# Start credits for semaphores whose first waits were for zero, and a single credit semaphore for the expert output buffers

A Trainium2 kernel in raw Bass, reviewed for correctness before it was run.

## The reference

~~~python
import numpy as np
import jax
import jax.numpy as jnp
def _softmax(x, axis=-1):
    return jax.nn.softmax(x, axis=axis)
def _gelu(x):
    return jax.nn.gelu(x, approximate=True)
def _silu(x):
    return jax.nn.silu(x)
def _sigmoid(x):
    return jax.nn.sigmoid(x)
def _layernorm(x, axis=-1, eps=1e-05):
    m = jnp.mean(x, axis=axis, keepdims=True)
    v = jnp.var(x, axis=axis, keepdims=True)
    return (x - m) / jnp.sqrt(v + eps)
def _scatter_add(tgt, idx, src, axis=0):
    return tgt.at[idx].add(src)
def _segment_sum(src, seg, n):
    return jax.ops.segment_sum(src, seg, n)
kernel_name = 'mk_lm_tower_d1_tok_ids1024_r4_5d1fcb'
def setup_inputs(seed: int=0):
    np.random.seed(seed)
    _w = jnp.asarray
    def _rec_inputs():
        import jax
        import jax.numpy as jnp
        _rk = jax.random.key(seed)
        x = jax.random.randint(jax.random.fold_in(_rk, 1), (16, 128), 0, 31993, jnp.int32)
        return x
    x = _rec_inputs()
    def _L0_tok_setup():
        import jax, jax.numpy as jnp
        import numpy as np
        VOCAB = 8000
        DIM = 256
        BATCH = 4
        SEQ = 512
        key = jax.random.key(seed)
        k_ids, k_emb = jax.random.split(key)
        token_ids = jax.random.randint(k_ids, (BATCH, SEQ), 0, VOCAB, dtype=jnp.int32)
        embedding = jax.random.truncated_normal(k_emb, -3.0, 3.0, (VOCAB, DIM), dtype=jnp.float32)
        return {'token_ids': token_ids, 'embedding': embedding}
    _L0_tok_all = _L0_tok_setup()
    _L0_tok_in = {k: v for k, v in _L0_tok_all.items() if k in ('embedding',)}
    del _L0_tok_all
    def _L0_attn_setup():
        import jax, jax.numpy as jnp
        import numpy as np
        BATCH = 1
        SEQ = 512
        D_MODEL = 256
        D_STATE = 16
        D_CONV = 4
        EXPAND = 2
        D_INNER = EXPAND * D_MODEL
        DT_RANK = (D_MODEL + 15) // 16
        EPS = 1e-05
        key = jax.random.key(seed)
        ks = jax.random.split(key, 8)
        s = lambda k, shape, scale=0.02: jax.random.normal(k, shape, jnp.float32) * scale
        return {'x': jax.random.normal(ks[0], (BATCH, SEQ, D_MODEL), jnp.float32), 'ln_w': jnp.ones((D_MODEL,), jnp.float32), 'ln_b': jnp.zeros((D_MODEL,), jnp.float32), 'W_in': s(ks[1], (2 * D_INNER, D_MODEL)), 'conv_w': s(ks[2], (D_INNER, D_CONV), 0.1), 'conv_b': jnp.zeros((D_INNER,), jnp.float32), 'W_xproj': s(ks[3], (DT_RANK + 2 * D_STATE, D_INNER)), 'W_dt': s(ks[4], (D_INNER, DT_RANK), 0.1), 'b_dt': s(ks[5], (D_INNER,), 0.1), 'A_log': jnp.log(jnp.broadcast_to(jnp.arange(1, D_STATE + 1, dtype=jnp.float32), (D_INNER, D_STATE))), 'Dskip': jnp.ones((D_INNER,), jnp.float32), 'W_out': s(ks[6], (D_MODEL, D_INNER))}
    _L0_attn_all = _L0_attn_setup()
    _L0_attn_in = {k: v for k, v in _L0_attn_all.items() if k in ('ln_w', 'ln_b', 'W_in', 'conv_w', 'conv_b', 'W_xproj', 'W_dt', 'b_dt', 'A_log', 'Dskip', 'W_out')}
    del _L0_attn_all
    def _L0_ffn_setup():
        import jax, jax.numpy as jnp
        import numpy as np
        N_EMBD = 256
        NUM_EXPERTS = 8
        TOP_K = 2
        def new_gelu(x):
            c = jnp.sqrt(2.0 / jnp.pi).astype(x.dtype)
            return 0.5 * x * (1.0 + jnp.tanh(c * (x + 0.044715 * x ** 3)))
        key = jax.random.key(seed)
        ks = jax.random.split(key, 6)
        C, E, H = (N_EMBD, NUM_EXPERTS, 4 * N_EMBD)
        x = jax.random.normal(ks[0], (4, 512, C), dtype=jnp.float32)
        router_w = 0.02 * jax.random.normal(ks[1], (E, C), dtype=jnp.float32)
        w1 = 0.02 * jax.random.normal(ks[2], (E, H, C), dtype=jnp.float32)
        b1 = jnp.zeros((E, H), dtype=jnp.float32)
        w2 = 0.02 * jax.random.normal(ks[3], (E, C, H), dtype=jnp.float32)
        b2 = jnp.zeros((E, C), dtype=jnp.float32)
        return {'x': x, 'router_w': router_w, 'w1': w1, 'b1': b1, 'w2': w2, 'b2': b2}
    _L0_ffn_all = _L0_ffn_setup()
    _L0_ffn_in = {k: v for k, v in _L0_ffn_all.items() if k in ('router_w', 'w1', 'b1', 'w2', 'b2')}
    del _L0_ffn_all
    return {'x': x, 'L0_tok_embedding': _L0_tok_in['embedding'], 'L0_attn_ln_w': _L0_attn_in['ln_w'], 'L0_attn_ln_b': _L0_attn_in['ln_b'], 'L0_attn_W_in': _L0_attn_in['W_in'], 'L0_attn_conv_w': _L0_attn_in['conv_w'], 'L0_attn_conv_b': _L0_attn_in['conv_b'], 'L0_attn_W_xproj': _L0_attn_in['W_xproj'], 'L0_attn_W_dt': _L0_attn_in['W_dt'], 'L0_attn_b_dt': _L0_attn_in['b_dt'], 'L0_attn_A_log': _L0_attn_in['A_log'], 'L0_attn_Dskip': _L0_attn_in['Dskip'], 'L0_attn_W_out': _L0_attn_in['W_out'], 'L0_ffn_router_w': _L0_ffn_in['router_w'], 'L0_ffn_w1': _L0_ffn_in['w1'], 'L0_ffn_b1': _L0_ffn_in['b1'], 'L0_ffn_w2': _L0_ffn_in['w2'], 'L0_ffn_b2': _L0_ffn_in['b2']}
def reference(x, L0_tok_embedding, L0_attn_ln_w, L0_attn_ln_b, L0_attn_W_in, L0_attn_conv_w, L0_attn_conv_b, L0_attn_W_xproj, L0_attn_W_dt, L0_attn_b_dt, L0_attn_A_log, L0_attn_Dskip, L0_attn_W_out, L0_ffn_router_w, L0_ffn_w1, L0_ffn_b1, L0_ffn_w2, L0_ffn_b2):
    import jax
    import jax.numpy as jnp
    def _L0_tok_ref(token_ids, embedding):
        import jax, jax.numpy as jnp
        import numpy as np
        VOCAB = 8000
        DIM = 256
        BATCH = 4
        SEQ = 512
        one_hot = jax.nn.one_hot(token_ids, VOCAB, dtype=embedding.dtype)
        return jnp.einsum('bsv,vd->bsd', one_hot, embedding)
    def _L0_attn_ref(x, ln_w, ln_b, W_in, conv_w, conv_b, W_xproj, W_dt, b_dt, A_log, Dskip, W_out):
        import jax, jax.numpy as jnp
        import numpy as np
        BATCH = 1
        SEQ = 512
        D_MODEL = 256
        D_STATE = 16
        D_CONV = 4
        EXPAND = 2
        D_INNER = EXPAND * D_MODEL
        DT_RANK = (D_MODEL + 15) // 16
        EPS = 1e-05
        residual = x
        mu = x.mean(-1, keepdims=True)
        var = x.var(-1, keepdims=True)
        xn = (x - mu) * jax.lax.rsqrt(var + EPS) * ln_w + ln_b
        xz = jnp.einsum('bld,ed->ble', xn, W_in)
        xc, z = jnp.split(xz, 2, axis=-1)
        L = xc.shape[1]
        xpad = jnp.pad(xc, ((0, 0), (D_CONV - 1, 0), (0, 0)))
        xconv = conv_b
        for k in range(D_CONV):
            xconv = xconv + xpad[:, k:k + L, :] * conv_w[:, k]
        xconv = jax.nn.silu(xconv)
        proj = jnp.einsum('bld,ed->ble', xconv, W_xproj)
        dt, Bm, Cm = jnp.split(proj, [DT_RANK, DT_RANK + D_STATE], axis=-1)
        dt = jax.nn.softplus(jnp.einsum('blr,dr->bld', dt, W_dt) + b_dt)
        A = -jnp.exp(A_log)
        deltaA = jnp.exp(dt[..., None] * A)
        deltaBu = dt[..., None] * Bm[:, :, None, :] * xconv[..., None]
        def combine(c1, c2):
            a1, b1 = c1
            a2, b2 = c2
            return (a2 * a1, a2 * b1 + b2)
        _, h = jax.lax.associative_scan(combine, (deltaA, deltaBu), axis=1)
        y = jnp.einsum('bldn,bln->bld', h, Cm) + xconv * Dskip
        y = y * jax.nn.silu(z)
        out = jnp.einsum('bld,od->blo', y, W_out)
        return out + residual
    def _L0_ffn_ref(x, router_w, w1, b1, w2, b2):
        import jax, jax.numpy as jnp
        import numpy as np
        N_EMBD = 256
        NUM_EXPERTS = 8
        TOP_K = 2
        def new_gelu(x):
            c = jnp.sqrt(2.0 / jnp.pi).astype(x.dtype)
            return 0.5 * x * (1.0 + jnp.tanh(c * (x + 0.044715 * x ** 3)))
        B, T, C = x.shape
        E = router_w.shape[0]
        x_flat = x.reshape(B * T, C)
        router_logits = x_flat @ router_w.T
        router_probs = jax.nn.softmax(router_logits, axis=-1)
        top_k_probs, top_k_idx = jax.lax.top_k(router_probs, TOP_K)
        top_k_probs = top_k_probs / (top_k_probs.sum(axis=-1, keepdims=True) + 1e-08)
        cw = (jax.nn.one_hot(top_k_idx, E, dtype=x.dtype) * top_k_probs[..., None]).sum(axis=1)
        output = jnp.zeros_like(x_flat)
        for e in range(E):
            h = new_gelu(x_flat @ w1[e].T + b1[e])
            out_e = h @ w2[e].T + b2[e]
            output = output + cw[:, e:e + 1] * out_e
        return output.reshape(B, T, C)
    h = _L0_tok_ref(x, L0_tok_embedding)
    h = h + _L0_attn_ref(_layernorm(h, axis=-1), L0_attn_ln_w, L0_attn_ln_b, L0_attn_W_in, L0_attn_conv_w, L0_attn_conv_b, L0_attn_W_xproj, L0_attn_W_dt, L0_attn_b_dt, L0_attn_A_log, L0_attn_Dskip, L0_attn_W_out)
    h = h + _L0_ffn_ref(_layernorm(h, axis=-1), L0_ffn_router_w, L0_ffn_w1, L0_ffn_b1, L0_ffn_w2, L0_ffn_b2)
    return h
_drawn_inputs = setup_inputs
def setup_inputs(seed=0):
    import zlib
    import numpy as np
    out = dict(_drawn_inputs(seed))
    spreads = {'L0_attn_ln_w': (1.0, 0.6),
     'L0_attn_ln_b': (0.0, 0.1),
     'L0_attn_conv_b': (0.0, 0.1),
     'L0_attn_Dskip': (1.0, 0.6),
     'L0_ffn_b1': (0.0, 0.325),
     'L0_ffn_b2': (0.0, 0.1)}
    factors = {'L0_attn_conv_w': 3.041,
     'L0_attn_W_xproj': 8.0,
     'L0_attn_W_dt': 8.0,
     'L0_attn_b_dt': 21.47,
     'L0_attn_A_log': 38.085}
    for name, (base, spread) in spreads.items():
        noise = np.random.default_rng([zlib.crc32(name.encode()), seed]).standard_normal(out[name].shape)
        drawn = base * np.exp(spread * noise) if base else spread * noise
        out[name] = jnp.asarray(drawn.astype(out[name].dtype))
    for name, factor in factors.items():
        out[name] = (out[name] * factor).astype(out[name].dtype)
    return out
~~~

## The kernel before

This version passed the check below.

Parts that the change does not touch are left out, as marked.

~~~python
from contextlib import ExitStack
import concourse.bass as bass
from concourse import mybir
ALU = mybir.AluOpType
ACT = mybir.ActivationFunctionType
F32 = mybir.dt.float32
I32 = mybir.dt.int32
U32 = mybir.dt.uint32
AX_X = mybir.AxisListType.X
class Chain:
    def __init__(self, eng, sem):
        self.eng, self.sem, self.base, self.local = eng, sem, 0, 0
    def then(self, ins):
        ins.then_inc(self.sem, 1)
        self.local += 1
    def settle(self):
        self.eng.wait_ge(self.sem, self.base + self.local)
    def enter(self, turn, per_turn):
        self.start, self.per_turn = self.base + self.local, per_turn
        self.base, self.local = self.start + turn * per_turn, 0
    def leave(self, turns):
        assert self.local == self.per_turn, (self.local, self.per_turn)
        self.base, self.local = self.start + turns * self.per_turn, 0
def tower_kernel(nc, ids, emb_w, ln_w, ln_b, w_in, conv_w, conv_b, w_xp, w_dt, b_dt, a_log, d_skip,
                 w_out, w_router, w1, b1, w2, b2, out):
    P = 128
    VOCAB, C = emb_w.shape
    L, SEQS = ids.shape
    DI = w_out.shape[0]
    NS = a_log.shape[1]
    R = w_dt.shape[0]
    PR = w_xp.shape[1]
    TAPS = conv_w.shape[1]
    E, _, H = w1.shape
    KC, ND, KH = C // P, DI // P, H // P
    GT = 4
    NG = SEQS // GT
    GW = GT * L
    TOPK = 2
    TILES = (TOPK * SEQS * L + E * (P - 1)) // P
    HB = H // 512
    EPS = 1e-5
    A_LOG_MAX = 84.0
    CSL = 4
    ABK = 2
    FB = 4
    assert L == P and PR == R + 2 * NS and TILES % 2 == 1 and ND == CSL == GT
    c_dram = nc.dram_tensor("c_rows", [NG * NS, GW], F32).ap()
    xs_dram = nc.dram_tensor("sorted_in", [TILES * P, C], F32).ap()
    ys_dram = nc.dram_tensor("sorted_out", [TILES * P, C], F32).ap()
    ctx = ExitStack()
    with ctx:
        def sb(name, shape, dt=F32):
            return ctx.enter_context(nc.sbuf_tensor(name, shape, dt))
        def sem(name):
            return ctx.enter_context(nc.semaphore(name))
# ... lines 57 to 60 left out
        iota_k = sb("iota_k", [P, SEQS])
        iota_t = sb("iota_t", [P, TILES])
        h_res = sb("h_res", [P, SEQS, C])
        st1 = sb("st1", [P, SEQS, 6])
# ... lines 65 to 77 left out
        slot_u = sb("slot_u", [P, TOPK, SEQS], U32)
        tile_e = sb("tile_e", [P, TILES], I32)
        router_sb = sb("router_sb", [P, KC, E])
        xt = sb("xt", [P, 2, C])
        xT = sb("xT", [P, 2, KC * P])
        hact = sb("hact", [P, 2, H])
        hT = sb("hT", [P, KH * P])
        yt = sb("yt", [P, 2, C])
        idx8 = sb("idx8", [P, SEQS, 8], U32)
        zero_row = sb("zero_row", [P, C])
        WORDS = 168 * 256
        arena = sb("arena", [P, WORDS])
        at = [0]
        def carve(*shape):
# ... lines 92 to 101 left out
            return v
        xconv = carve(NG, ND, GW)
        zgate = carve(NG, ND, GW)
        dt_sb = carve(NG, ND, GW)
        projT = carve(NG, GW)
        wxp_sb = carve(ND, PR)
        wdt_sb = carve(DI)
# ... lines 109 to 113 left out
        bdt_sb = carve(ND)
        a_sb = carve(ND, NS)
        dskip_sb = carve(ND)
        dtu = carve(ND, GW)
# ... lines 118 to 158 left out
        off_e = carve(E)
        cmp_t = carve(TILES, E)
        tile_f = carve(TILES)
        slot_f = carve(TOPK, SEQS)
        picked = carve(TOPK, SEQS, E)
        at[0] = 0
        rows = carve(TOPK, SEQS, C)
        psum = [ctx.enter_context(nc.psum_tensor(f"bank{b}", [P, 512], F32)) for b in range(8)]
        y_ps, a_ps, b_ps, o_ps = psum[0:ND], psum[4:4 + ABK], psum[6], psum[7]
        ids_in, weights_in, setup_done = sem("ids_in"), sem("weights_in"), sem("setup_done")
        emb_in = [sem(f"emb_in{g}") for g in range(NG)]
        ids_clean, var_ready, std_ready, a_exp, a_ready_neg = (
            sem("ids_clean"), sem("var_ready"), sem("std_ready"), sem("a_exp"), sem("a_neg"))
        xn_ready, xnT_ready, front_ready = sem("xn_ready"), sem("xnT_ready"), sem("front_ready")
        conv_started, conv_done, xconv_ready, zgate_ready = (
            sem("conv_started"), sem("conv_done"), sem("xconv_ready"), sem("zgate_ready"))
        proj_ready, c_stored, step_read, step_logged, dt_ready = (
            sem("proj_ready"), sem("c_stored"), sem("step_read"), sem("step_logged"), sem("dt_ready"))
        c_in = [sem(f"c_in{k}") for k in range(CSL)]
        decay_ready, b_ready, dbu_ready, scan_ready, g_ready, g_used = (
            sem("decay_ready"), sem("b_ready"), sem("dbu_ready"), sem("scan_ready"), sem("g_ready"), sem("g_used"))
        y_ready, yg_ready, mix_ready, h2_ready = sem("y_ready"), sem("yg_ready"), sem("mix_ready"), sem("h2_ready")
        x2_ready, x2_turned, x2T_ready, logits_ready = (
            sem("x2_ready"), sem("x2_turned"), sem("x2T_ready"), sem("logits_ready"))
        shifted, expo_ready, hot_ready, ranks_ready, slots_ready, lists_ready = (
            sem("shifted"), sem("expo_ready"), sem("hot_ready"), sem("ranks_ready"), sem("slots_ready"),
            sem("lists_ready"))
        zero_stored, scattered, mixer_done = sem("zero_stored"), sem("scattered"), sem("mixer_done")
        b_in, experts_ready = sem("bias_in"), sem("experts_ready")
        e_in = [sem(f"expert_in{e}") for e in range(E)]
        x_in = [sem(f"xt_in{k}") for k in range(2)]
        y_out = [sem(f"yt_stored{k}") for k in range(2)]
        xt_turned, xT_ready, up_ready, biased, hact_ready, hid_turned, hT0_ready, hT1_ready, down_ready, yt_ready = (
            sem("xt_turned"), sem("xT_ready"), sem("up_ready"), sem("biased"), sem("hact_ready"), sem("hid_turned"),
            sem("hT0_ready"), sem("hT1_ready"), sem("down_ready"), sem("yt_ready"))
        rows_in = [sem(f"rows_in{g}") for g in range(NG)]
        final_ready, out_stored = sem("final_ready"), sem("out_stored")
        dtu_ready, rows_clear, pool_turns, a_bounded = sem("dtu_ready"), sem("rows_clear"), sem("pool_turns"), sem("a_bounded")
        dve_chain, act_chain, pool_chain = sem("dve_chain"), sem("act_chain"), sem("pool_chain")
        def bc(ap, axis, *shape):
            return ap.unsqueeze(axis).broadcast_to([P, *shape])
        def seqs(ap):
            return ap.rearrange("p (s t) -> p s t", t=L)
        FRONT = KC + 2 * ND + 1 + ND
        T_AT, X_AT, Z_AT, P_AT, D_AT = 0, KC, KC + ND, KC + 2 * ND, KC + 2 * ND + 1
# ... lines 204 to 207 left out
        def _(sp):
            sp.dma_start(id_raw[:, :], ids).then_inc(ids_in, 16)
            loads = [
                (lnw_sb, ln_w.rearrange("(k p) -> p k", p=P)), (lnb_sb, ln_b.rearrange("(k p) -> p k", p=P)),
# ... lines 212 to 220 left out
            ]
            assert len(loads) == 12
            for dst, src in loads:
                sp.dma_start(dst, src, allow_slow_non_contiguous=True).then_inc(weights_in, 16)
            sp.wait_ge(setup_done, 1)
            with sp.Fori(0, TILES) as i:
                sp.dma_start(xs_dram[bass.ts(i, P), :], zero_row[:, :]).then_inc(zero_stored, 16)
            with sp.Fori(0, NG) as g:
                sp.wait_ge(proj_ready, g + 1)
                sp.dma_start(c_dram[bass.ts(g, NS), :], projT[R + NS:PR, g, :]).then_inc(c_stored, 16)
            sp.wait_ge(c_stored, 16 * NG)
            sp.wait_ge(dt_ready, ND * NG)
            def load_c(q, k):
                sp.dma_start(c_bc[:, k, :], c_dram[bass.ds(q, 1), :].broadcast_to([P, GW])).then_inc(c_in[k], 16)
            for k in range(CSL):
                load_c(k, k)
            with sp.Fori(1, NG * NS // CSL) as m:
                for k in range(CSL):
                    q = m * CSL + k
                    sp.wait_ge(g_ready, ND + ND * (q - CSL + 1))
                    load_c(q, k)
            sp.wait_ge(mixer_done, 1)
            sp.dma_start(b1_bc.rearrange("p e h -> p (e h)"),
                         b1.rearrange("(a e) h -> a (e h)", a=1).broadcast_to([P, E * H])).then_inc(b_in, 16)
            sp.dma_start(b2_bc.rearrange("p e c -> p (e c)"),
                         b2.rearrange("(a e) c -> a (e c)", a=1).broadcast_to([P, E * C])).then_inc(b_in, 16)
            for e in range(E):
                sp.dma_start(w1_sb[:, e, :, :], w1[e].rearrange("(k p) h -> p k h", p=P)).then_inc(e_in[e], 16)
                if e < W2_EARLY:
                    sp.dma_start(w2_sb[:, e, :, :], w2[e].rearrange("(k p) c -> p k c", p=P)).then_inc(e_in[e], 16)
            sp.wait_ge(lists_ready, 1)
            sp.wait_ge(scattered, 16 * TOPK * SEQS)
            def load_x(i, k):
                sp.dma_start(xt[:, k, :], xs_dram[bass.ts(i, P), :]).then_inc(x_in[k], 16)
            load_x(0, 0)
            load_x(1, 1)
            for e in range(W2_EARLY, E):
                sp.dma_start(w2_sb[:, e, :, :], w2[e].rearrange("(k p) c -> p k c", p=P)).then_inc(e_in[e], 16)
            sp.wait_ge(b_in, 32)
            for e in range(E):
                sp.wait_ge(e_in[e], 32)
                sp.sem_inc(experts_ready, 1)
            with sp.Fori(0, TILES // 2 - 1) as m:
                for k in range(2):
                    i = 2 * m + 2 + k
                    sp.wait_ge(xt_turned, i - 1)
                    load_x(i, k)
            sp.wait_ge(xt_turned, TILES - 2)
            load_x(TILES - 1, 0)
        @block.gpsimd
        def _(pool):
            chain = Chain(pool, pool_chain)
            nc.gpsimd.memset(zero_row[:, :], 0.0).then_inc(setup_done, 1)
            chain.then(nc.gpsimd.memset(ident[:, :], 0.0))
            chain.then(nc.gpsimd.memset(before[:, :], 1.0))
            chain.then(nc.gpsimd.memset(ones[:, :], 1.0))
            chain.then(nc.gpsimd.iota(iota_e[:, :], [[1, E]], 0, 0, allow_small_or_imprecise_dtypes=True))
            chain.then(nc.gpsimd.iota(iota_k[:, :], [[P, SEQS]], 0, 0, allow_small_or_imprecise_dtypes=True))
            chain.then(nc.gpsimd.iota(iota_t[:, :], [[1, TILES]], 0, 0, allow_small_or_imprecise_dtypes=True))
            chain.settle()
            nc.gpsimd.affine_select(out=ident[:, :], in_=ident[:, :], compare_op=ALU.not_equal, fill=1.0,
                                    base=0, pattern=[[-1, P]], channel_multiplier=1).then_inc(setup_done, 1)
            nc.gpsimd.affine_select(out=before[:, :], in_=before[:, :], compare_op=ALU.is_gt, fill=0.0,
                                    base=0, pattern=[[1, P]], channel_multiplier=-1).then_inc(setup_done, 1)
            pool.wait_ge(ids_clean, 1)
            for i in range(SEQS):
                nc.gpsimd.indirect_dma_start(
                    out=h_res[:, i, :], out_offset=None, in_=emb_w,
                    in_offset=bass.IndirectOffsetOnAxis(ap=id_u[:, i:i + 1], axis=0)).then_inc(emb_in[i // GT], 16)
            with pool.Fori(0, NG) as g:
                chain.enter(g, 3 * ND)
                def past():
                    pool.sem_inc(pool_turns, 1)
                for d in range(ND):
                    k = d % 2
                    pool.wait_ge(step_logged, g * ND + d + 1)
                    past()
                    chain.then(nc.gpsimd.tensor_scalar(sp_t[:, k, :], sp_e[:, k, :], 1.0, -1.0, ALU.add, ALU.add))
# ... lines 299 to 306 left out
                    nc.gpsimd.tensor_tensor(dt_sb[:, g, d, :], sp_t[:, k, :], sp_r[:, k, :],
                                            ALU.add).then_inc(dt_ready, 1)
                chain.leave(NG)
            pool.sem_inc(g_ready, ND)
            with pool.Fori(0, NG * NS // CSL) as m:
                for k in range(CSL):
                    for d in range(ND):
                        u = (m * CSL + k) * ND + d
                        if d == 0:
                            pool.wait_ge(c_in[k], 16 * m + 16)
                        pool.wait_ge(scan_ready, ABK + u + 1)
                        pool.wait_ge(g_used, u + 1)
                        nc.gpsimd.tensor_tensor(g_buf[:, d, :], h_buf[:, d, :], c_bc[:, k, :],
                                                ALU.mult).then_inc(g_ready, 1)
            pool.wait_ge(zero_stored, 16 * TILES)
            pool.wait_ge(slots_ready, 1)
            for j in range(TOPK):
                for i in range(SEQS):
                    nc.gpsimd.indirect_dma_start(
                        out=xs_dram, out_offset=bass.IndirectOffsetOnAxis(ap=slot_u[:, j, i:i + 1], axis=0),
                        in_=x2[:, i, :], in_offset=None).then_inc(scattered, 16)
            def store(i, k):
                pool.wait_ge(yt_ready, i + 1)
                pool.dma_start(ys_dram[bass.ts(i, P), :], yt[:, k, :]).then_inc(y_out[k], 16)
            with pool.Fori(0, TILES // 2) as m:
                store(2 * m, 0)
                store(2 * m + 1, 1)
            store(TILES - 1, 0)
            pool.wait_ge(y_out[0], 16 * (TILES // 2 + 1))
            pool.wait_ge(y_out[1], 16 * (TILES // 2))
            for i in range(SEQS):
                for j in range(TOPK):
                    nc.gpsimd.indirect_dma_start(
                        out=rows[:, j, i, :], out_offset=None, in_=ys_dram,
                        in_offset=bass.IndirectOffsetOnAxis(ap=slot_u[:, j, i:i + 1], axis=0)
                    ).then_inc(rows_in[i // GT], 16)
            for i in range(SEQS):
                pool.wait_ge(final_ready, i + 1)
                pool.dma_start(out[i], h_res[:, i, :]).then_inc(out_stored, 16)
            pool.wait_ge(out_stored, 16 * SEQS)
        @block.scalar
        def _(act):
            chain = Chain(act, act_chain)
            for r in range(2):
                act.wait_ge(var_ready, r + 1)
                nc.scalar.activation(std[:, :], std[:, :], ACT.Sqrt).then_inc(std_ready, 1)
            act.wait_ge(weights_in, 16 * 12)
            act.wait_ge(a_bounded, 1)
            nc.scalar.activation(a_sb, a_sb, ACT.Exp).then_inc(a_exp, 1)
            act.wait_ge(rows_clear, 1)
            with act.Fori(0, NG) as g:
                chain.enter(g, 2 * ND)
                for c in range(KC):
                    act.wait_ge(front_ready, g * FRONT + T_AT + c + 1)
                    nc.scalar.activation(xnT[:, c, :], fbank(T_AT + c)[:, :], ACT.Identity,
                                         bias=lnb_sb[:, c:c + 1], scale=lnw_sb[:, c:c + 1]).then_inc(xnT_ready, 1)
                def conv_start(d):
                    act.wait_ge(xconv_ready, g * ND + max(d - 1, 0))
                    act.wait_ge(front_ready, g * FRONT + X_AT + d + 1)
                    nc.scalar.activation(conv_acc[:, d % 2, :], fbank(X_AT + d)[:, :], ACT.Identity,
                                         bias=convb_sb[:, d:d + 1],
                                         scale=convw_sb[:, d, TAPS - 1:TAPS]).then_inc(conv_started, 1)
                def conv_end(d):
                    act.wait_ge(conv_done, g * ND + d + 1)
                    nc.scalar.activation(xconv[:, g, d, :], conv_acc[:, d % 2, :], ACT.Silu).then_inc(xconv_ready, 1)
                conv_start(0)
                for d in range(1, ND):
                    conv_start(d)
                    conv_end(d - 1)
                conv_end(ND - 1)
                for d in range(ND):
                    act.wait_ge(front_ready, g * FRONT + Z_AT + d + 1)
                    nc.scalar.activation(zgate[:, g, d, :], fbank(Z_AT + d)[:, :], ACT.Silu).then_inc(zgate_ready, 1)
                act.wait_ge(front_ready, g * FRONT + P_AT + 1)
                nc.scalar.activation(projT[0:PR, g, :], fbank(P_AT)[0:PR, :], ACT.Copy).then_inc(proj_ready, 1)
                for d in range(ND):
                    k = d % 2
                    bank = fbank(D_AT + d)
                    act.wait_ge(front_ready, g * FRONT + D_AT + d + 1)
                    act.wait_ge(dt_ready, g * ND + max(d - 1, 0))
                    chain.then(nc.scalar.activation(sp_e[:, k, :], bank[:, :], ACT.Abs, bias=bdt_sb[:, d:d + 1]))
                    nc.scalar.activation(sp_r[:, k, :], bank[:, :], ACT.Relu,
                                         bias=bdt_sb[:, d:d + 1]).then_inc(step_read, 1)
                    chain.settle()
                    chain.then(nc.scalar.activation(sp_e[:, k, :], sp_e[:, k, :], ACT.Exp, scale=-1.0))
                    chain.settle()
                    nc.scalar.activation(dt_sb[:, g, d, :], sp_e[:, k, :], ACT.Ln, bias=1.0).then_inc(step_logged, 1)
                chain.leave(NG)
            act.wait_ge(a_ready_neg, 1)
            act.wait_ge(dt_ready, ND * NG)
            with act.Fori(0, NG) as g:
                with act.Fori(0, NS) as n:
                    for d in range(ND):
                        u = (g * NS + n) * ND + d
                        act.wait_ge(scan_ready, u + 1)
                        nc.scalar.activation(seqs(a_ps[d % ABK][:, :])[:, :, 1:L], seqs(dt_sb[:, g, d, :])[:, :, 1:L],
                                             ACT.Exp, scale=a_sb[:, d, bass.ds(n, 1)]).then_inc(decay_ready, 1)
            act.wait_ge(var_ready, 3)
            nc.scalar.activation(std[:, :], std[:, :], ACT.Sqrt).then_inc(std_ready, 1)
            for i in range(SEQS):
                act.wait_ge(x2_turned, i + 1)
                nc.scalar.activation(x2T[:, i % 2, :], psum[i % 2][:, 0:KC * P], ACT.Copy).then_inc(x2T_ready, 1)
            act.wait_ge(shifted, 1)
            nc.scalar.activation(ex, ex, ACT.Exp).then_inc(expo_ready, 1)
            def up(i, k):
                act.wait_ge(xt_turned, i + 1)
                nc.scalar.activation(xT[:, k, :], psum[6][:, 0:KC * P], ACT.Copy).then_inc(xT_ready, 1)
                for b in range(HB):
                    act.wait_ge(biased, HB * i + b + 1)
                    nc.scalar.activation(hact[:, k, bass.ts(b, 512)], psum[2 * k + b][:, :],
                                         ACT.Gelu_apprx_tanh).then_inc(hact_ready, 1)
            def down(i, k):
                act.wait_ge(hid_turned, 2 * i + 1)
                nc.scalar.activation(hT[:, 0:512], psum[4][:, :], ACT.Copy).then_inc(hT0_ready, 1)
            up(0, 0)
            with act.Fori(0, TILES // 2) as m:
                for k in range(2):
                    up(2 * m + k + 1, 1 - k)
                    down(2 * m + k, k)
            down(TILES - 1, 0)
        @block.vector
        def _(dve):
            chain = Chain(dve, dve_chain)
            dve.wait_ge(ids_in, 16)
            chain.then(nc.vector.tensor_copy(id_f[:, :], id_raw[:, :]))
            chain.settle()
            chain.then(nc.vector.tensor_scalar(id_c[:, :], id_f[:, :], 0.0, float(VOCAB - 1), ALU.max, ALU.min))
            chain.settle()
            nc.vector.tensor_copy(id_u[:, :], id_c[:, :]).then_inc(ids_clean, 1)
            chain.then(nc.vector.tensor_tensor(id_ok[:, :], id_c[:, :], id_f[:, :], ALU.is_equal))
            chain.settle()
            nc.vector.memset(projT, 0.0).then_inc(rows_clear, 1)
            for i in range(SEQS):
                if i % GT == 0:
                    dve.wait_ge(emb_in[i // GT], 16 * GT)
# ... lines 442 to 469 left out
            dve.wait_ge(weights_in, 16 * 12)
            with dve.Fori(0, NG) as g:
                chain.enter(g, GT + (TAPS - 2) * ND)
                for j in range(GT):
# ... lines 474 to 479 left out
                for d in range(ND):
                    dve.wait_ge(conv_started, g * ND + d + 1)
                    x_in_ps, acc = seqs(fbank(X_AT + d)[:, :]), seqs(conv_acc[:, d % 2, :])
                    for back in range(1, TAPS):
                        ins = nc.vector.scalar_tensor_tensor(
                            out=acc[:, :, back:L], in0=x_in_ps[:, :, 0:L - back],
                            scalar=convw_sb[:, d, TAPS - 1 - back:TAPS - back], in1=acc[:, :, back:L],
                            op0=ALU.mult, op1=ALU.add)
                        if back < TAPS - 1:
                            chain.then(ins)
                            chain.settle()
                        else:
                            ins.then_inc(conv_done, 1)
                chain.leave(NG)
            dve.wait_ge(dt_ready, ND * NG)
            for k in range(ABK):
                nc.vector.memset(seqs(a_ps[k][:, :])[:, :, 0:1], 0.0).then_inc(scan_ready, 1)
            with dve.Fori(0, NG) as g:
                chain.enter(g, ND + 2 * GT + GT)
                for d in range(ND):
                    nc.vector.tensor_tensor(dtu[:, d, :], dt_sb[:, g, d, :], xconv[:, g, d, :],
                                            ALU.mult).then_inc(dtu_ready, 1)
                with dve.Fori(0, NS) as n:
                    q = g * NS + n
                    def input_of(d):
                        if d == 0:
                            dve.wait_ge(dtu_ready, g * ND + ND)
                            dve.wait_ge(b_ready, q + 1)
                        nc.vector.tensor_tensor(dbu[:, d, :], dtu[:, d, :], b_ps[:, :],
                                                ALU.mult).then_inc(dbu_ready, 1)
                    def scan_of(d):
                        u = q * ND + d
                        dve.wait_ge(decay_ready, u + 1)
                        dve.wait_ge(dbu_ready, u + 1)
                        dve.wait_ge(g_ready, u + 1)
                        nc.vector.tensor_tensor_scan(h_buf[:, d, :], a_ps[d % ABK][:, :], dbu[:, d, :], 0.0,
                                                     ALU.mult, ALU.add).then_inc(scan_ready, 1)
                    input_of(0)
                    for d in range(1, ND):
                        input_of(d)
                        scan_of(d - 1)
                    scan_of(ND - 1)
                for d in range(ND):
                    dve.wait_ge(y_ready, g * ND + d + 1)
                    chain.then(nc.vector.scalar_tensor_tensor(
# ... lines 525 to 527 left out
                    nc.vector.tensor_tensor(yg[:, d, :], yg[:, d, :], zgate[:, g, d, :],
                                            ALU.mult).then_inc(yg_ready, 1)
                for j in range(GT):
                    i = g * GT + j
# ... lines 532 to 540 left out
                    chain.then(nc.vector.bn_stats(st1[:, i, :], h_res[:, i, :]))
                chain.leave(NG)
            chain.settle()
            dve.sem_inc(mixer_done, 1)
            reciprocal_root(mv3, rstd3, 3)
            for i in range(SEQS):
# ... lines 547 to 551 left out
            for i in range(SEQS):
                chain.then(nc.vector.max(top8[:, i, :], lg[:, i, :]))
            chain.settle()
            nc.vector.tensor_tensor(ex, lg, top8[:, :, 0:1].broadcast_to([P, SEQS, E]),
# ... lines 556 to 604 left out
            chain.then(nc.vector.tensor_tensor(off_e, cum_e, nt_e, ALU.subtract))
            chain.then(nc.vector.tensor_tensor(cmp_t, bc(cum_e, 1, TILES, E), bc(iota_t[:, :], 2, TILES, E), ALU.is_le))
            chain.settle()
            chain.then(nc.vector.tensor_scalar(off_e, off_e, float(P), None, ALU.mult))
# ... lines 609 to 625 left out
            chain.settle()
            dve.sem_inc(lists_ready, 1)
            def up(i, k):
                e = dve.value_load(tile_e[0:1, bass.ds(i, 1)], min_val=0, max_val=E - 1)
                for b in range(HB):
                    dve.wait_ge(up_ready, HB * i + b + 1)
                    nc.vector.tensor_tensor(psum[2 * k + b][:, :], psum[2 * k + b][:, :],
                                            b1_bc[:, bass.ds(e, 1), bass.ts(b, 512)], ALU.add).then_inc(biased, 1)
            def down(i, k):
                e = dve.value_load(tile_e[0:1, bass.ds(i, 1)], min_val=0, max_val=E - 1)
                dve.wait_ge(hid_turned, 2 * i + 2)
                nc.vector.tensor_copy(hT[:, 512:1024], psum[5][:, :]).then_inc(hT1_ready, 1)
                dve.wait_ge(down_ready, i + 1)
                dve.wait_ge(y_out[k], 16 * (i // 2) if isinstance(i, int) else 16 * half[0])
                nc.vector.tensor_tensor(yt[:, k, :], psum[7][:, 0:C], b2_bc[:, bass.ds(e, 1), :],
                                        ALU.add).then_inc(yt_ready, 1)
            half = [0]
            dve.wait_ge(b_in, 32)
            up(0, 0)
            with dve.Fori(0, TILES // 2) as m:
                half[0] = m
                for k in range(2):
                    up(2 * m + k + 1, 1 - k)
                    down(2 * m + k, k)
            down(TILES - 1, 0)
            for i in range(SEQS):
                if i % GT == 0:
                    dve.wait_ge(rows_in[i // GT], 16 * TOPK * GT)
                chain.then(nc.vector.scalar_tensor_tensor(
                    out=h_res[:, i, :], in0=rows[:, 0, i, :], scalar=gate[:, 0, i:i + 1], in1=h_res[:, i, :],
                    op0=ALU.mult, op1=ALU.add))
                chain.settle()
                nc.vector.scalar_tensor_tensor(
                    out=h_res[:, i, :], in0=rows[:, 1, i, :], scalar=gate[:, 1, i:i + 1], in1=h_res[:, i, :],
                    op0=ALU.mult, op1=ALU.add).then_inc(final_ready, 1)
        @block.tensor
        def _(pe):
            def mm(dst, lhsT, rhs, first=True, last=True):
                return nc.tensor.matmul(dst, lhsT, rhs, start=first, stop=last)
            pe.wait_ge(setup_done, 3)
            pe.wait_ge(weights_in, 16 * 12)
            with pe.Fori(0, NG) as g:
                pe.wait_ge(step_read, g * ND)
                pe.wait_ge(xn_ready, g * GT + GT)
                for c in range(KC):
                    for j in range(GT):
                        ins = nc.tensor.transpose(fbank(T_AT + c)[:, bass.ts(j, P)], xn4[:, j, bass.ts(c, P)],
                                                  ident[:, :])
                    ins.then_inc(front_ready, 1)
                pe.wait_ge(xnT_ready, g * KC + KC)
                for d in range(2 * ND):
                    k = X_AT + d
                    last_use = k - FB
                    if last_use >= Z_AT:
                        pe.wait_ge(zgate_ready, g * ND + last_use - Z_AT + 1)
                    elif last_use >= X_AT:
                        pe.wait_ge(conv_done, g * ND + last_use - X_AT + 1)
                    for c in range(KC):
                        ins = mm(fbank(k)[:, :], win_sb[:, c, bass.ts(d, P)], xnT[:, c, :], c == 0, c == KC - 1)
                    ins.then_inc(front_ready, 1)
                pe.wait_ge(xconv_ready, g * ND + ND)
                pe.wait_ge(zgate_ready, g * ND + P_AT - FB - Z_AT + 1)
                for d in range(ND):
                    ins = mm(fbank(P_AT)[0:PR, :], wxp_sb[:, d, :], xconv[:, g, d, :], d == 0, d == ND - 1)
                ins.then_inc(front_ready, 1)
                pe.wait_ge(zgate_ready, g * ND + ND)
                pe.wait_ge(proj_ready, g + 1)
                for d in range(ND):
                    mm(fbank(D_AT + d)[:, :], wdt_sb[0:R, bass.ts(d, P)], projT[0:R, g, :]).then_inc(front_ready, 1)
            pe.sem_inc(g_used, ND)
            pe.wait_ge(dt_ready, ND * NG)
            with pe.Fori(0, NG) as g:
                def b_row(n):
                    pe.wait_ge(dbu_ready, (g * NS + n) * ND)
                    mm(b_ps[:, :], ident[:, R + n:R + n + 1].broadcast_to([P, P]),
                       projT[:, g, :]).then_inc(b_ready, 1)
                def y_add(n):
                    for d in range(ND):
                        if n == 0 and d == 0:
                            pe.wait_ge(yg_ready, g * ND)
                        pe.wait_ge(g_ready, ND + (g * NS + n) * ND + d + 1)
                        mm(y_ps[d][:, :], ident[:, :], g_buf[:, d, :], n == 0, n == NS - 1).then_inc(g_used, 1)
                b_row(0)
                for n in range(1, NS):
                    b_row(n)
                    y_add(n - 1)
                y_add(NS - 1)
                for d in range(ND):
                    pe.wait_ge(g_used, ND + g * NS * ND + (NS - 1) * ND + d + 1)
                    pe.sem_inc(y_ready, 1)
                pe.wait_ge(yg_ready, g * ND + ND)
                for j in range(GT):
                    if j == 2:
                        pe.wait_ge(h2_ready, g * GT + j)
                    for d in range(ND):
                        ins = mm(o_ps[:, (j % 2) * C:(j % 2 + 1) * C], yg[:, d, bass.ts(j, P)], wout_sb[:, d, :],
                                 d == 0, d == ND - 1)
                    if j % 2:
                        ins.then_inc(mix_ready, 1)
            for i in range(SEQS):
                pe.wait_ge(x2_ready, i + 1)
                if i >= 2:
                    pe.wait_ge(x2T_ready, i - 1)
                for c in range(KC):
                    ins = nc.tensor.transpose(psum[i % 2][:, bass.ts(c, P)], x2[:, i, bass.ts(c, P)], ident[:, :])
                ins.then_inc(x2_turned, 1)
                pe.wait_ge(x2T_ready, i + 1)
                for c in range(KC):
                    ins = mm(psum[2][:, bass.ts(i, E)], x2T[:, i % 2, bass.ts(c, P)], router_sb[:, c, :],
                             c == 0, c == KC - 1)
                ins.then_inc(logits_ready, 1)
            pe.wait_ge(hot_ready, 1)
            mm(psum[3][:, 0:SEQS * E], before[:, :], hot.rearrange("p i e -> p (i e)"))
            mm(psum[4][:, 0:SEQS * E], ones[:, :], hot.rearrange("p i e -> p (i e)")).then_inc(ranks_ready, 1)
            pe.wait_ge(lists_ready, 1)
            def up(i, k):
                pe.wait_ge(x_in[k], 16 * (half[0] + 1))
                pe.wait_ge(xT_ready, i)
                for c in range(KC):
                    ins = nc.tensor.transpose(psum[6][:, bass.ts(c, P)], xt[:, k, bass.ts(c, P)], ident[:, :])
                ins.then_inc(xt_turned, 1)
                e = pe.value_load(tile_e[0:1, bass.ds(i, 1)], min_val=0, max_val=E - 1)
                pe.wait_ge(experts_ready, e + 1)
                pe.wait_ge(xT_ready, i + 1)
                for b in range(HB):
                    for c in range(KC):
                        ins = mm(psum[2 * k + b][:, :], xT[:, k, bass.ts(c, P)],
                                 w1_sb[:, bass.ds(e, 1), c, bass.ts(b, 512)], c == 0, c == KC - 1)
                    ins.then_inc(up_ready, 1)
            def down(i, k):
                e = pe.value_load(tile_e[0:1, bass.ds(i, 1)], min_val=0, max_val=E - 1)
                for b in range(2):
                    pe.wait_ge(hact_ready, HB * i + b + 1)
                    pe.wait_ge((hT0_ready, hT1_ready)[b], i)
                    for j in range(4):
                        ins = nc.tensor.transpose(psum[4 + b][:, bass.ts(j, P)], hact[:, k, bass.ts(4 * b + j, P)],
                                                  ident[:, :])
                    ins.then_inc(hid_turned, 1)
                pe.wait_ge(yt_ready, i)
                pe.wait_ge(hT0_ready, i + 1)
                pe.wait_ge(hT1_ready, i + 1)
                for h in range(KH):
                    ins = mm(psum[7][:, 0:C], hT[:, bass.ts(h, P)], w2_sb[:, bass.ds(e, 1), h, :], h == 0, h == KH - 1)
                ins.then_inc(down_ready, 1)
            half = [0]
            up(0, 0)
            with pe.Fori(0, TILES // 2) as m:
                half[0] = m
                up(2 * m + 1, 1)
                down(2 * m, 0)
                half[0] = m + 1
                up(2 * m + 2, 0)
                down(2 * m + 1, 1)
            down(TILES - 1, 0)
def kernel(x, L0_tok_embedding, L0_attn_ln_w, L0_attn_ln_b, L0_attn_W_in, L0_attn_conv_w, L0_attn_conv_b,
           L0_attn_W_xproj, L0_attn_W_dt, L0_attn_b_dt, L0_attn_A_log, L0_attn_Dskip, L0_attn_W_out,
# ... lines 782 to 795 left out
    for name, a in given.items():
        a = _np.ascontiguousarray(a)
        arrays[f"in_{name}"] = a
        args.append(nc.dram_tensor(f"in_{name}", a.shape, _mybir.dt.from_np(a.dtype), kind="ExternalInput").ap())
    seqs, length = x.shape
    shape = (seqs, length, L0_tok_embedding.shape[1])
    args.append(nc.dram_tensor("out", shape, _mybir.dt.float32, kind="ExternalOutput").ap())
# ... lines 803 to 806 left out
~~~

## The change

Several waits in the kernel asked for a count of zero on their first trip. The change gives each such semaphore one increment at the head of the engine that produces it and adds one to every wait on it, so every first wait names a real increment. It also replaces the two store semaphores of the double-buffered `yt` with one store semaphore, waited on by the Pool queue after each store. A credit semaphore, `yt_free`, starts at two and hands buffers back to VectorE.

~~~diff
--- before.py
+++ after.py
@@ -186,9 +186,9 @@
         zero_stored, scattered, mixer_done = sem("zero_stored"), sem("scattered"), sem("mixer_done")
         b_in, experts_ready = sem("bias_in"), sem("experts_ready")
         e_in = [sem(f"expert_in{e}") for e in range(E)]
         x_in = [sem(f"xt_in{k}") for k in range(2)]
-        y_out = [sem(f"yt_stored{k}") for k in range(2)]
+        y_out, yt_free = sem("yt_stored"), sem("yt_free")
         xt_turned, xT_ready, up_ready, biased, hact_ready, hid_turned, hT0_ready, hT1_ready, down_ready, yt_ready = (
             sem("xt_turned"), sem("xT_ready"), sem("up_ready"), sem("biased"), sem("hact_ready"), sem("hid_turned"),
             sem("hT0_ready"), sem("hT1_ready"), sem("down_ready"), sem("yt_ready"))
         rows_in = [sem(f"rows_in{g}") for g in range(NG)]
@@ -228,9 +228,9 @@
             with sp.Fori(0, NG) as g:
                 sp.wait_ge(proj_ready, g + 1)
                 sp.dma_start(c_dram[bass.ts(g, NS), :], projT[R + NS:PR, g, :]).then_inc(c_stored, 16)
             sp.wait_ge(c_stored, 16 * NG)
-            sp.wait_ge(dt_ready, ND * NG)
+            sp.wait_ge(dt_ready, 1 + ND * NG)
             def load_c(q, k):
                 sp.dma_start(c_bc[:, k, :], c_dram[bass.ds(q, 1), :].broadcast_to([P, GW])).then_inc(c_in[k], 16)
             for k in range(CSL):
                 load_c(k, k)
@@ -269,8 +269,10 @@
             load_x(TILES - 1, 0)
         @block.gpsimd
         def _(pool):
             chain = Chain(pool, pool_chain)
+            pool.sem_inc(dt_ready, 1)
+            pool.sem_inc(yt_free, 2)
             nc.gpsimd.memset(zero_row[:, :], 0.0).then_inc(setup_done, 1)
             chain.then(nc.gpsimd.memset(ident[:, :], 0.0))
             chain.then(nc.gpsimd.memset(before[:, :], 1.0))
             chain.then(nc.gpsimd.memset(ones[:, :], 1.0))
@@ -325,16 +327,16 @@
                     nc.gpsimd.indirect_dma_start(
                         out=xs_dram, out_offset=bass.IndirectOffsetOnAxis(ap=slot_u[:, j, i:i + 1], axis=0),
                         in_=x2[:, i, :], in_offset=None).then_inc(scattered, 16)
             def store(i, k):
-                pool.wait_ge(yt_ready, i + 1)
-                pool.dma_start(ys_dram[bass.ts(i, P), :], yt[:, k, :]).then_inc(y_out[k], 16)
+                pool.wait_ge(yt_ready, 1 + i + 1)
+                pool.dma_start(ys_dram[bass.ts(i, P), :], yt[:, k, :]).then_inc(y_out, 16)
+                pool.wait_ge(y_out, 16 * i + 16)
+                pool.sem_inc(yt_free, 1)
             with pool.Fori(0, TILES // 2) as m:
                 store(2 * m, 0)
                 store(2 * m + 1, 1)
             store(TILES - 1, 0)
-            pool.wait_ge(y_out[0], 16 * (TILES // 2 + 1))
-            pool.wait_ge(y_out[1], 16 * (TILES // 2))
             for i in range(SEQS):
                 for j in range(TOPK):
                     nc.gpsimd.indirect_dma_start(
                         out=rows[:, j, i, :], out_offset=None, in_=ys_dram,
@@ -346,8 +348,10 @@
             pool.wait_ge(out_stored, 16 * SEQS)
         @block.scalar
         def _(act):
             chain = Chain(act, act_chain)
+            for started in (xconv_ready, step_read, xT_ready, hT0_ready):
+                act.sem_inc(started, 1)
             for r in range(2):
                 act.wait_ge(var_ready, r + 1)
                 nc.scalar.activation(std[:, :], std[:, :], ACT.Sqrt).then_inc(std_ready, 1)
             act.wait_ge(weights_in, 16 * 12)
@@ -360,9 +364,9 @@
                     act.wait_ge(front_ready, g * FRONT + T_AT + c + 1)
                     nc.scalar.activation(xnT[:, c, :], fbank(T_AT + c)[:, :], ACT.Identity,
                                          bias=lnb_sb[:, c:c + 1], scale=lnw_sb[:, c:c + 1]).then_inc(xnT_ready, 1)
                 def conv_start(d):
-                    act.wait_ge(xconv_ready, g * ND + max(d - 1, 0))
+                    act.wait_ge(xconv_ready, 1 + g * ND + max(d - 1, 0))
                     act.wait_ge(front_ready, g * FRONT + X_AT + d + 1)
                     nc.scalar.activation(conv_acc[:, d % 2, :], fbank(X_AT + d)[:, :], ACT.Identity,
                                          bias=convb_sb[:, d:d + 1],
                                          scale=convw_sb[:, d, TAPS - 1:TAPS]).then_inc(conv_started, 1)
@@ -382,9 +386,9 @@
                 for d in range(ND):
                     k = d % 2
                     bank = fbank(D_AT + d)
                     act.wait_ge(front_ready, g * FRONT + D_AT + d + 1)
-                    act.wait_ge(dt_ready, g * ND + max(d - 1, 0))
+                    act.wait_ge(dt_ready, 1 + g * ND + max(d - 1, 0))
                     chain.then(nc.scalar.activation(sp_e[:, k, :], bank[:, :], ACT.Abs, bias=bdt_sb[:, d:d + 1]))
                     nc.scalar.activation(sp_r[:, k, :], bank[:, :], ACT.Relu,
                                          bias=bdt_sb[:, d:d + 1]).then_inc(step_read, 1)
                     chain.settle()
@@ -392,9 +396,9 @@
                     chain.settle()
                     nc.scalar.activation(dt_sb[:, g, d, :], sp_e[:, k, :], ACT.Ln, bias=1.0).then_inc(step_logged, 1)
                 chain.leave(NG)
             act.wait_ge(a_ready_neg, 1)
-            act.wait_ge(dt_ready, ND * NG)
+            act.wait_ge(dt_ready, 1 + ND * NG)
             with act.Fori(0, NG) as g:
                 with act.Fori(0, NS) as n:
                     for d in range(ND):
                         u = (g * NS + n) * ND + d
@@ -426,8 +430,10 @@
             down(TILES - 1, 0)
         @block.vector
         def _(dve):
             chain = Chain(dve, dve_chain)
+            for started in (dbu_ready, yg_ready, hT1_ready, yt_ready):
+                dve.sem_inc(started, 1)
             dve.wait_ge(ids_in, 16)
             chain.then(nc.vector.tensor_copy(id_f[:, :], id_raw[:, :]))
             chain.settle()
             chain.then(nc.vector.tensor_scalar(id_c[:, :], id_f[:, :], 0.0, float(VOCAB - 1), ALU.max, ALU.min))
@@ -490,9 +496,9 @@
                             chain.settle()
                         else:
                             ins.then_inc(conv_done, 1)
                 chain.leave(NG)
-            dve.wait_ge(dt_ready, ND * NG)
+            dve.wait_ge(dt_ready, 1 + ND * NG)
             for k in range(ABK):
                 nc.vector.memset(seqs(a_ps[k][:, :])[:, :, 0:1], 0.0).then_inc(scan_ready, 1)
             with dve.Fori(0, NG) as g:
                 chain.enter(g, ND + 2 * GT + GT)
@@ -509,9 +515,9 @@
                                                 ALU.mult).then_inc(dbu_ready, 1)
                     def scan_of(d):
                         u = q * ND + d
                         dve.wait_ge(decay_ready, u + 1)
-                        dve.wait_ge(dbu_ready, u + 1)
+                        dve.wait_ge(dbu_ready, 1 + u + 1)
                         dve.wait_ge(g_ready, u + 1)
                         nc.vector.tensor_tensor_scan(h_buf[:, d, :], a_ps[d % ABK][:, :], dbu[:, d, :], 0.0,
                                                      ALU.mult, ALU.add).then_inc(scan_ready, 1)
                     input_of(0)
@@ -635,16 +641,14 @@
                 e = dve.value_load(tile_e[0:1, bass.ds(i, 1)], min_val=0, max_val=E - 1)
                 dve.wait_ge(hid_turned, 2 * i + 2)
                 nc.vector.tensor_copy(hT[:, 512:1024], psum[5][:, :]).then_inc(hT1_ready, 1)
                 dve.wait_ge(down_ready, i + 1)
-                dve.wait_ge(y_out[k], 16 * (i // 2) if isinstance(i, int) else 16 * half[0])
+                dve.wait_ge(yt_free, i + 1)
                 nc.vector.tensor_tensor(yt[:, k, :], psum[7][:, 0:C], b2_bc[:, bass.ds(e, 1), :],
                                         ALU.add).then_inc(yt_ready, 1)
-            half = [0]
             dve.wait_ge(b_in, 32)
             up(0, 0)
             with dve.Fori(0, TILES // 2) as m:
-                half[0] = m
                 for k in range(2):
                     up(2 * m + k + 1, 1 - k)
                     down(2 * m + k, k)
             down(TILES - 1, 0)
@@ -664,9 +668,9 @@
                 return nc.tensor.matmul(dst, lhsT, rhs, start=first, stop=last)
             pe.wait_ge(setup_done, 3)
             pe.wait_ge(weights_in, 16 * 12)
             with pe.Fori(0, NG) as g:
-                pe.wait_ge(step_read, g * ND)
+                pe.wait_ge(step_read, 1 + g * ND)
                 pe.wait_ge(xn_ready, g * GT + GT)
                 for c in range(KC):
                     for j in range(GT):
                         ins = nc.tensor.transpose(fbank(T_AT + c)[:, bass.ts(j, P)], xn4[:, j, bass.ts(c, P)],
@@ -682,9 +686,9 @@
                         pe.wait_ge(conv_done, g * ND + last_use - X_AT + 1)
                     for c in range(KC):
                         ins = mm(fbank(k)[:, :], win_sb[:, c, bass.ts(d, P)], xnT[:, c, :], c == 0, c == KC - 1)
                     ins.then_inc(front_ready, 1)
-                pe.wait_ge(xconv_ready, g * ND + ND)
+                pe.wait_ge(xconv_ready, 1 + g * ND + ND)
                 pe.wait_ge(zgate_ready, g * ND + P_AT - FB - Z_AT + 1)
                 for d in range(ND):
                     ins = mm(fbank(P_AT)[0:PR, :], wxp_sb[:, d, :], xconv[:, g, d, :], d == 0, d == ND - 1)
                 ins.then_inc(front_ready, 1)
@@ -692,18 +696,18 @@
                 pe.wait_ge(proj_ready, g + 1)
                 for d in range(ND):
                     mm(fbank(D_AT + d)[:, :], wdt_sb[0:R, bass.ts(d, P)], projT[0:R, g, :]).then_inc(front_ready, 1)
             pe.sem_inc(g_used, ND)
-            pe.wait_ge(dt_ready, ND * NG)
+            pe.wait_ge(dt_ready, 1 + ND * NG)
             with pe.Fori(0, NG) as g:
                 def b_row(n):
-                    pe.wait_ge(dbu_ready, (g * NS + n) * ND)
+                    pe.wait_ge(dbu_ready, 1 + (g * NS + n) * ND)
                     mm(b_ps[:, :], ident[:, R + n:R + n + 1].broadcast_to([P, P]),
                        projT[:, g, :]).then_inc(b_ready, 1)
                 def y_add(n):
                     for d in range(ND):
                         if n == 0 and d == 0:
-                            pe.wait_ge(yg_ready, g * ND)
+                            pe.wait_ge(yg_ready, 1 + g * ND)
                         pe.wait_ge(g_ready, ND + (g * NS + n) * ND + d + 1)
                         mm(y_ps[d][:, :], ident[:, :], g_buf[:, d, :], n == 0, n == NS - 1).then_inc(g_used, 1)
                 b_row(0)
                 for n in range(1, NS):
@@ -712,9 +716,9 @@
                 y_add(NS - 1)
                 for d in range(ND):
                     pe.wait_ge(g_used, ND + g * NS * ND + (NS - 1) * ND + d + 1)
                     pe.sem_inc(y_ready, 1)
-                pe.wait_ge(yg_ready, g * ND + ND)
+                pe.wait_ge(yg_ready, 1 + g * ND + ND)
                 for j in range(GT):
                     if j == 2:
                         pe.wait_ge(h2_ready, g * GT + j)
                     for d in range(ND):
@@ -739,15 +743,15 @@
             mm(psum[4][:, 0:SEQS * E], ones[:, :], hot.rearrange("p i e -> p (i e)")).then_inc(ranks_ready, 1)
             pe.wait_ge(lists_ready, 1)
             def up(i, k):
                 pe.wait_ge(x_in[k], 16 * (half[0] + 1))
-                pe.wait_ge(xT_ready, i)
+                pe.wait_ge(xT_ready, 1 + i)
                 for c in range(KC):
                     ins = nc.tensor.transpose(psum[6][:, bass.ts(c, P)], xt[:, k, bass.ts(c, P)], ident[:, :])
                 ins.then_inc(xt_turned, 1)
                 e = pe.value_load(tile_e[0:1, bass.ds(i, 1)], min_val=0, max_val=E - 1)
                 pe.wait_ge(experts_ready, e + 1)
-                pe.wait_ge(xT_ready, i + 1)
+                pe.wait_ge(xT_ready, 1 + i + 1)
                 for b in range(HB):
                     for c in range(KC):
                         ins = mm(psum[2 * k + b][:, :], xT[:, k, bass.ts(c, P)],
                                  w1_sb[:, bass.ds(e, 1), c, bass.ts(b, 512)], c == 0, c == KC - 1)
@@ -755,16 +759,16 @@
             def down(i, k):
                 e = pe.value_load(tile_e[0:1, bass.ds(i, 1)], min_val=0, max_val=E - 1)
                 for b in range(2):
                     pe.wait_ge(hact_ready, HB * i + b + 1)
-                    pe.wait_ge((hT0_ready, hT1_ready)[b], i)
+                    pe.wait_ge((hT0_ready, hT1_ready)[b], 1 + i)
                     for j in range(4):
                         ins = nc.tensor.transpose(psum[4 + b][:, bass.ts(j, P)], hact[:, k, bass.ts(4 * b + j, P)],
                                                   ident[:, :])
                     ins.then_inc(hid_turned, 1)
-                pe.wait_ge(yt_ready, i)
-                pe.wait_ge(hT0_ready, i + 1)
-                pe.wait_ge(hT1_ready, i + 1)
+                pe.wait_ge(yt_ready, 1 + i)
+                pe.wait_ge(hT0_ready, 1 + i + 1)
+                pe.wait_ge(hT1_ready, 1 + i + 1)
                 for h in range(KH):
                     ins = mm(psum[7][:, 0:C], hT[:, bass.ts(h, P)], w2_sb[:, bass.ds(e, 1), h, :], h == 0, h == KH - 1)
                 ins.then_inc(down_ready, 1)
             half = [0]
~~~

## The check

The check is the build for the chip, then a run in the instruction-level simulator with its race detector on. The run must end, and the outputs must be finite and agree with the reference within bounds. The ways it can end:

A. it passes
B. a data race: two accesses to the same memory (SBUF, PSUM or DRAM) that nothing orders, a PSUM bank conflict among them
C. a semaphore race: a wait that different increments can meet, or an increment or clear that is not ordered with a wait and can change what the wait sees
D. deadlock or hang: instructions wait on each other for ever, whether the build finds the cycle, the simulator stops, or the run times out
E. NaN or inf turns up in an output or on the way
F. wrong values: finite, but they differ from the reference by more than the check allows
G. a read of memory that was never written or still holds another tile's data, or an access out of bounds
H. the build refuses the kernel: no space, an operand or instruction that the hardware rules do not allow, or a check of the builder such as low-precision accumulation
I. the chip stops the program with an error

## The review, before the run

**Highest risk: a shifted semaphore with an unshifted wait.** Nine semaphores gain a start count of one. A missed wait would run one step early, and a wait shifted without its credit would hang.

- `dt_ready` (Pool): the waits on SP, ACT, DVE and PE for `1 + ND * NG` equal 1 + 16 = 17, which is the final count. ACT's own `1 + g * ND + max(d - 1, 0)` is shifted.
- `xconv_ready` (ACT): `conv_start` and PE's `1 + g * ND + ND` are both shifted.
- `step_read` (ACT): PE's wait is the only visible one, and it is shifted. Eight lines of the Pool softplus are not shown. `3 * ND` chain steps need two more chained instructions there, with three settle/`past` pairs around them, which accounts for all eight.
- `xT_ready`, `hT0_ready` (ACT) and `hT1_ready` (DVE): both waits in PE `up` are shifted, as are all those in PE `down`.
- `dbu_ready` (DVE): `scan_of` waits for `1 + u + 1` and `b_row` for `1 + (g * NS + n) * ND`. Both are correct.
- `yg_ready` (DVE): PE's two waits are shifted.
- `yt_ready` (DVE): the Pool store waits for `1 + i + 1` and PE for `1 + i`. After `down(0)` the count is 2, as store 0 needs.

**Who increments.** Every credit comes from the engine that makes the later increments, ahead of them in its program. No wait can therefore be met by a mixture of unordered sources. The old code already had this form in `pe.sem_inc(g_used, ND)` followed by matmul increments, and in `pool.sem_inc(g_ready, ND)`. A credit larger than the first wait is also not new: Pool waits for `g_used` at 1 after a step of 4, just as DVE now waits for `yt_free` at 1 after a step of 2.

**`yt` reuse, the place that deserves the least trust.** DVE writes `yt[:, k, :]` for tile i after `dve.wait_ge(yt_free, i + 1)`. The count is 2 plus the number of finished stores.
- Tile 0 needs 1 and tile 1 needs 2, both covered by the credit.
- Tile 2 needs 3, so store 0 must have finished.
- In general, i + 1 requires i - 1 finished stores. These are stores 0 to i - 2, and store i - 2 is the last reader of that half.

Pool raises `yt_free` only after `pool.wait_ge(y_out, 16 * i + 16)`. Only one store is in flight on `y_out`, so partial increments from two DMAs cannot add up to the wait. The Trainium skill's DMA page, on why a DMA increments by 16, says that only the full count means the data has landed, and the code waits for exactly that.

**`ys_dram` before the gathers.** TILES = (4096 + 1016) // 128 = 39. The last store waits for 16 * 38 + 16 = 624, all 39 stores. The removed final waits are covered.

**Deadlock.** Store i needs `yt_ready` for tile i, and DVE tile i needs store i - 2. PE tile i needs DVE tile i - 1 for `psum[7]`. None of these edges points to a later tile. Pool has no other duty in that loop, so blocking on its own store costs overlap but closes no cycle.

**Builder matters.** The semaphore total is unchanged, with `yt_stored` and `yt_free` replacing two. Integer-plus-loop-expression waits already existed, for example `ABK + u + 1`. DVE's `half` served only the removed wait, and PE defines its own. Increments at the head of a block already existed on SP and Pool, neither of which waits first.

**Data path.** Shapes, PSUM banks, dtypes, aliasing of `rows` over the arena, and arithmetic are untouched. `rows` is still gathered only after every tile's `yt_ready` and store. Each ordering edge is the old one or stronger, since two stores could previously overlap.

The remaining doubt is an unseen wait on a shifted semaphore in the omitted lines, or a detector objection to the many early `sem_inc` calls.

A 87%, B 3%, C 4%, D 3%, E 0.5%, F 0.5%, G 0.5%, H 1%, I 0.5%.

Forecast: A

## The result

The version passed the check.

## Which parts matter

Each of these was run through the same check:

- the change without its part at lines 686 to 716 (from `pe.wait_ge(xconv_ready, g * ND + ND)`) of the kernel before: failed with a data race ("PsumBankConflict: PSUM bank conflict (core 0): PE WRITE(bank6) and the earlier DVE READ(bank6) both use PSUM bank 6, partitions 0-31, and nothing orders them: the earlier instruction is DVE instruction #199 and engine PE is only synchronized with DVE instructions through #197. Two engines may not access one 2048-byte PSUM bank within the same 32-partition quadrant at the same time, reads included and whether or not their bytes overlap (here partitions 0-127 on DVE and 0-127 on PE): the bank is one single-ported RAM per partition and the hardware does not")
- the change without its part at lines 743 to 766 (from `pe.wait_ge(xT_ready, i)`) of the kernel before: read memory that it had not written, or went out of bounds ("RuntimeError: Attempt to read data for sbuf tensor xT (id: 31) accessed memory that's uninitialized")

## Why

The change adds one to the count of nine semaphores and one to the wait values. It holds because both moves were made together, and the two runs with a part left out show what half of the move does.

**`b_ps` in the mixer.** PE writes bank 6 in `b_row`, and DVE reads it in `input_of`. The guard is `pe.wait_ge(dbu_ready, 1 + (g * NS + n) * ND)`. Four reads are made per step, so `b_row(1)` of the first group needs 1 + 4 = 5: the credit and four finished products. With the PE waits of that stretch put back, the same wait asks for 4. The credit and three products meet it, while the fourth product may still be reading.

The run without that part failed with a PSUM bank conflict on bank 6, PE write against DVE read, with PE synchronised two DVE instructions short. In code order the last two `input_of` calls have one `scan_of` between them, which fits a gap from #197 to #199. The message names no loop trip.

That part also puts back the waits on `xconv_ready`, `dt_ready` and `yg_ready`. The report concerns only the bank 6 pair, so it says nothing of these separately. The `xconv_ready` one may be covered anyway. The next line waits for `g * ND + P_AT - FB - Z_AT + 1`, which is `g * ND + 1` on `zgate_ready`. ACT reaches that increment only after its last `conv_end` of the group. That is read from code order; it was not run on its own.

**`xT` in the expert loop.** ACT fills `xT`, and PE reads it after `pe.wait_ge(xT_ready, 1 + i + 1)`. For tile 0 this asks for 2: the credit and one real copy. Unshifted it asks for 1, which the credit alone meets. The run without that part failed by reading `xT` uninitialised, so the credit had stood in for a copy. The `hT0_ready`, `hT1_ready` and `yt_ready` waits in `down` belong to the same part. They are exposed by the same arithmetic, but the run stopped before it could show them.

**`yt` and its stores.** DVE writes tile i after `dve.wait_ge(yt_free, i + 1)`. The count is two plus the finished stores, so tile 2 needs store 0, the last reader of its half. Pool returns a buffer only after `pool.wait_ge(y_out, 16 * i + 16)`. One store is in flight at a time, so one semaphore is enough. A starting credit of three would have let tile 2 overwrite a half still being stored, and a credit of zero would have stopped DVE at tile 0, before Pool had anything to store. Neither was run.

**`ys_dram` before the gathers.** The final waits on the two old semaphores are gone. The wait inside the last `store` replaces them: 16 * 38 + 16 = 624, all 39 stores.

**Why the credits do not race.** Each comes from the engine that makes the later increments, at the head of its program. The old code already had a credit from the producing engine, ahead of its later increments though not at the head of its program, in `pe.sem_inc(g_used, ND)`.

**Not settled.** No run removed the credits, the `yt_free` scheme, the shifted waits on SP, ACT, DVE and Pool, or PE's shifted wait on `step_read`. Those rest on the counts above and on the whole version passing.

## On a chip

The thresholds assume that every semaphore stands at zero when the kernel starts, and the printed code clears none. The Trainium skill's DMA page requires zero at a semaphore's first DMA use; for the compute semaphores nothing shown settles it. Each store now waits for its own completion before the next is issued, and what that costs on a chip was not measured.

## The review in hindsight

The forecast was right. The step that decided it was the search for "a shifted semaphore with an unshifted wait", made semaphore by semaphore against every printed wait. Its prediction, "A missed wait would run one step early", is what both runs with a part left out show. On `dbu_ready` the early step became a bank conflict, and on `xT_ready` it became a read of memory never written.

The `yt` count was also sound. It worked the rule from the credit of two to "store i - 2 is the last reader of that half", and it tied the single store semaphore to one store in flight. No real flaw shows. The review could have said which failure each missed shift would give, since the first use of a buffer and its later reuse fail differently.

## What to carry to other kernels

When a semaphore that counts finished work is given a starting credit so that its first wait is not for zero, list every wait on it on every engine and raise each by the same amount. A credit that stands for free buffers, as on `yt_free`, is different: raising its waits by the credit would cancel it and stop the first writer. With a credit of one, a wait left behind is met one real event early. In the runs here that gave a PSUM bank conflict where a bank was being reused, and an uninitialised read where the credit stood in for a fill. When two DMA semaphores are merged into one, check that only one DMA is in flight on it at each wait, or that the wait asks for the full count of all that can be in flight, because the Trainium skill's DMA page says that increments of a later DMA can fill the count of a wait before the earlier one has fully landed.
